# A change to a kernel

A Trainium2 kernel in raw Bass. Each change is traced through the code before it is run; then its result is given, and at the end why.

## The inputs

The reference program's inputs, by name, type and shape:

~~~text
L0_attn_x: float32 [2, 2048, 256]
L0_attn_W_in: float32 [256, 1024]
L0_attn_conv_w: float32 [4, 1, 512]
L0_attn_conv_b: float32 [512]
L0_attn_W_x: float32 [512, 96]
L0_attn_W_dt: float32 [64, 512]
L0_attn_b_dt: float32 [512]
L0_attn_A_log: float32 [512, 16]
L0_attn_D: float32 [512]
L0_attn_W_out: float32 [512, 256]
L0_ffn_gate_w: float32 [15, 256]
L0_ffn_fc1_w: float32 [15, 512, 256]
L0_ffn_fc1_b: float32 [15, 512]
L0_ffn_geglu_mult: float32 [15, 256]
L0_ffn_fc2_w: float32 [15, 256, 256]
L0_ffn_fc2_b: float32 [15, 256]
L0_ffn_s_fc1_w: float32 [1024, 256]
L0_ffn_s_fc1_b: float32 [1024]
L0_ffn_s_geglu_mult: float32 [512]
L0_ffn_s_fc2_w: float32 [256, 512]
L0_ffn_s_fc2_b: float32 [256]
~~~

## The kernel

This version passes the check below. Parts that the changes do not touch are left out, as marked.

~~~python
import concourse.bass as bass
from concourse import mybir
from contextlib import ExitStack
def mamba_moe_block(nc, x, w_in, conv_w, conv_b, w_x, w_dt, b_dt, a_log, d_skip, w_out, gate_w,
                    packs, fc2_b, ident_in, tri_in, prio_in, restart_in, tiles_in, rows_in, out):
    fp32 = mybir.dt.float32
    u32 = mybir.dt.uint32
    ALU = mybir.AluOpType
    ACT = mybir.ActivationFunctionType
    AX = mybir.AxisListType
    P = 128
    B, L, DM = x.shape
    KM = DM // P
    ND = w_out.shape[1]
    DIN = ND * P
# ... lines 16 to 20 left out
    TC = 512
    NT = TC // P
    CPB = L // TC
    NC = B * CPB
    TT = NC * NT
    E = gate_w.shape[2]
    TOPK = 3
    NF = 2
    F = NF * P
    W1, B1, W2, MU = 0, KM * 2 * F, KM * 2 * F + 2 * NF, KM * 2 * F + 2 * NF + NF * DM
    PACK = MU + NF
    ST = 256
    NST = ST // P
    NS = 2
    NG = N // NS
    DAR = 4
    SLOT_TILES = (TOPK * B * L + E * (ST - 1)) // ST
    TILES_IN = tiles_in.shape[1]
    MAXT = B * L // ST
    assert packs.shape[2] == PACK and packs.shape[0] == E + 2 and NC % 2 == 0
    assert SLOT_TILES <= TILES_IN
    xf = x.rearrange("b (t p) d -> p (b t) d", p=P)
    xc = x.rearrange("b (c t p) d -> (b c) p t d", p=P, t=NT)
    outc = out.rearrange("b (c t p) d -> (b c) p t d", p=P, t=NT)
    def dram(name, shape):
        return nc.dram_tensor(name, shape, fp32, kind="Internal").ap()
    bc_dram = dram("bc_rows", [2, 2, N, TC])
    xnT_dram = dram("xn_transposed", [NC, P, KM * TC])
# ... lines 49 to 54 stand in the diff
    xsl = x_slots.rearrange("(g t p) d -> g p t d", p=P, t=NST)
    yr = y_rows[TRASH:TRASH + TOPK * B * L, :].rearrange("(k c t p) d -> k c p t d", k=TOPK, t=NT, p=P)
    ctx = ExitStack()
    with ctx:
        def sb(name, shape, dt=fp32):
            return ctx.enter_context(nc.sbuf_tensor(name, shape, dt))
        def pb(name):
            return ctx.enter_context(nc.psum_tensor(name, [P, 512], fp32))
        def sem(name):
            return ctx.enter_context(nc.semaphore(name))
        ident = sb("ident", [P, P])
        tiles = sb("tiles", [P, TILES_IN])
        rows_of = sb("rows_of", [P, NC * TOPK * NT + 2 * NST])
        win = sb("win", [P, KM, 2 * DIN])
        wx = sb("wx", [P, ND, XD])
        wdt = sb("wdt", [R, DIN])
        wout = sb("wout", [P, ND, DM])
        gw = sb("gw", [P, KM, E])
        cw = sb("cw", [P, ND, TAPS])
        cb = sb("cb", [P, ND])
        bdt = sb("bdt", [P, ND])
        al = sb("al", [P, ND * N])
        am = sb("am", [P, ND * N])
# ... lines 78 to 84 stand in the diff
                             for i in range(4))
        U = [U0, U1]
        gy = [region[:, i * TOPK * NT * DM:(i + 1) * TOPK * NT * DM].rearrange("p (k d) -> p k d", d=DM)
              for i in range(2)]
        scanbuf = sb("scanbuf", [P, 12 * NS * TC])
        tables = [scanbuf[:, i * TT * E:(i + 1) * TT * E] for i in range(14)]
        lgT = [scanbuf[0:E, (14 + i) * TC:(15 + i) * TC] for i in range(2)]
        def group(i):
            return scanbuf[:, i * NS * TC:(i + 1) * NS * TC].rearrange("p (n t) -> p n t", n=NS)
        h = [group(i) for i in range(3)]
        hC = [group(3 + i) for i in range(3)]
        dA = [group(6 + i) for i in range(DAR)]
        se = [group(10)[:, i, :] for i in range(2)]
        sw = [group(11)[:, i, :] for i in range(2)]
        spreadbuf = sb("spreadbuf", [P, 4 * NS * TC])
        Bb = [spreadbuf[:, i * NS * TC:(i + 1) * NS * TC].rearrange("p (n t) -> p n t", n=NS) for i in (0, 1)]
        Cb = [spreadbuf[:, i * NS * TC:(i + 1) * NS * TC].rearrange("p (n t) -> p n t", n=NS) for i in (2, 3)]
        sresT = sb("sresT", [P, NT, 2 * P])
        gT = sb("gT", [P, 2, NT, P])
        early, early2 = sresT[:, :, :].rearrange("p t d -> p (t d)"), gT[:, :, :, :].rearrange("p i t d -> p (i t d)")
        tri, ones = early[:, 0:P], early[:, P:2 * P]
        st = early[:, 2 * P:2 * P + TT * 6]
        lo = 2 * P + TT * 6
        mean, var, dev, rstd, ra, rb = (early[:, lo + i * TT:lo + (i + 1) * TT] for i in range(6))
        top = early[:, lo + 6 * TT:lo + 9 * TT].rearrange("p (k t) -> p k t", k=TOPK)
        prio, restart = early2[:, 0:TT * E], early2[:, TT * E:2 * TT * E]
        big = scanbuf[:, 8 * NS * TC:8 * NS * TC + TILES_IN * E]
        xn_early = [group(8 + i) for i in range(2)]
        comb = sb("comb", [P, TT * (E + 1)])
        cnt = sb("cnt", [P, E])
        one_e = sb("one_e", [P, E])
        incl = sb("incl", [P, E])
        base = sb("base", [P, E])
        tef = sb("tef", [P, TILES_IN])
        te = sb("te", [P, TILES_IN], u32)
        slot = sb("slot", [P, NC * TOPK * NT], u32)
        wk = sb("wk", [P, NC * TOPK * NT])
        ix = [sb(f"ix{i}", [P, TOPK * NT], u32) for i in range(4)]
        xa = sb("xa", [P, 2, NT, DM])
        xnT = [sb(f"xnT{i}", [P, KM, TC]) for i in range(2)]
        xnTs = sb("xnTs", [P, KM, TC])
        xr = sb("xr", [P, ND, HALO + TC])
        xdb = sb("xdb", [XD, TC])
        combT = sb("combT", [E + 1, TC])
        state = sb("state", [P, ND * N])
        wp = [sb(f"wp{i}", [P, PACK]) for i in range(2)]
# ... lines 131 to 137 stand in the diff
        def expert(i, n):
            at = 2 * NST * ROW + i * 512
            return moebuf[:, at:at + 512].rearrange("p (n t) -> p n t", n=n)
        xsT, ys, eact = ([expert(2 * k + i, n) for i in range(2)] for k, n in enumerate((KM, NST, NF)))
        iy = [sb(f"iy{i}", [P, NST], u32) for i in range(4)]
        trash = [rows_of[:, NC * TOPK * NT + i * NST:NC * TOPK * NT + (i + 1) * NST] for i in range(2)]
        y = [pb(f"y{i}") for i in range(4)]
        fh = [pb(f"fh{i}") for i in range(3)]
        po = pb("po")
        dBu, yT = y[0:2], y[2:4]
        s_mark = sem("waits_taken")
        s_const0 = sem("routing_constants_loaded")
        s_const = sem("constants_loaded")
        s_am = sem("decay_exponentiated")
        s_init = sem("constants_set")
        s_made = sem("constants_made")
        s_xq = [sem(f"x_quarter_{i}") for i in range(4)]
        s_v = sem("vector_steps")
        s_bn = sem("row_statistics")
        s_var = sem("variance_ready")
        s_sd = sem("deviation_ready")
        s_xn = sem("xn_ready")
        s_T = sem("xn_transposed_psum")
        s_xnT = sem("xnT_copied")
        s_xts = [sem(f"xnT_stored_{i}") for i in range(2)]
        s_xrs = [sem(f"xn_rows_stored_{i}") for i in range(4)]
        s_rt = sem("routing_done")
# ... lines 165 to 171 left out
        s_zf = sem("slots_zeroed")
# ... lines 173 to 202 left out
        s_t1 = sem("softplus_rounding")
        s_t2 = sem("softplus_corrected")
        s_dl = sem("delta_ready")
        s_du = sem("du_ready")
        s_dA = sem("dA_ready")
        s_dBu = sem("dBu_ready")
        s_h = sem("h_ready")
        s_st = sem("state_kept")
        s_hC = sem("hC_ready")
        s_ns = sem("y_accumulated")
        s_yg = sem("y_gated")
        s_mw = [sem(f"expert_fc1_weights_{i}") for i in range(2)]
        s_mv = [sem(f"expert_fc2_weights_{i}") for i in range(2)]
        s_mx = [sem(f"slot_rows_{i}") for i in range(2)]
        s_mw2 = sem("expert_fc2_scaled")
        s_mT = sem("slot_rows_transposed")
        s_mTc = sem("slot_rowsT_copied")
        s_mf1 = sem("expert_gate_half_ready")
        s_mf2 = sem("expert_up_half_ready")
        s_mg = sem("expert_gelu_ready")
        s_ma = sem("expert_product_ready")
        s_m2 = sem("expert_fc2_ready")
        s_my = sem("slot_out_copied")
        s_mys = [sem(f"slot_out_scattered_{i}") for i in range(2)]
        s_row = sem("row_numbers_staged")
        s_iy = sem("output_rows_made")
        s_gy = [sem(f"rows_gathered_{i}") for i in range(2)]
# ... lines 230 to 235 stand in the diff
        VFRONT = 4
        NQ = NC * 2 * 2 * NG
        LEAD = 3
        side = [("inx", 0, j) for j in range(ND)] + [("xp", 0), ("dt", 0, 0), ("dt", 0, 1)]
        for c in range(NC):
            side += [("dt", c, 2)] + [("back", c - 1, 2)] * (c > 0)
            side += [("dt", c, 3)] + [("back", c - 1, 3)] * (c > 0)
            side += [("out", c - 1, 0), ("out", c - 1, 1)] * (c > 0)
            side += [("inx", c + 1, j) for j in range(ND)] * (c < NC - 1)
            side += [("ct", c), ("res", c, 0), ("res", c, 1), ("res", c, 2), ("res", c, 3), ("back", c, 0)]
            side += [("xp", c + 1), ("dt", c + 1, 0)] * (c < NC - 1) + [("back", c, 1)]
            side += [("dt", c + 1, 1)] * (c < NC - 1)
        side += [("back", NC - 1, 2), ("back", NC - 1, 3), ("out", NC - 1, 0), ("out", NC - 1, 1)]
        before = {job: i for i, job in enumerate(side)}
        def after(*job):
            return before[job] + 1
        def at_least(eng, sem, count):
            if count > 0:
                eng.wait_ge(sem, count)
        def place(q):
            return q // 32, q % 32 // 16, q % 16 // 2, q % 32 // 16 * 2 + q % 2, q // 2
        FIRST, PERIOD = 69, 3
        SHARED, SPERIOD = 2, 8
        SCATTER = 8
        gate_bank = (fh[0], fh[1], fh[2], fh[0])
        up_bank = (fh[1], fh[2], fh[0], fh[1])
        out_bank = (fh[2], fh[0])
# ... lines 263 to 265 left out
        def shared_at(s):
            c, step = divmod(s - SHARED, SPERIOD)
            return (c, step) if 0 <= c < NC else (None, None)
# ... lines 269 to 273 left out
        def over_e(r):
            return r.unsqueeze(2).to_broadcast([P, TT, E])
# ... lines 276 to 284 left out
        def _(sp):
# ... lines 286 to 288 left out
            for i in range(4):
                sp.dma_start(xall[:, i * 8 * DM:(i + 1) * 8 * DM].rearrange("p (t d) -> p t d", d=DM),
                             xf[:, i * 8:(i + 1) * 8, :]).then_inc(s_xq[i], 16)
# ... lines 292 to 361 left out
            for s in range(NQ):
# ... lines 363 to 368 left out
                if tile_at(s, -2) is not None:
# ... lines 370 to 372 left out
                elif tile_at(s, -1) is not None:
                    load_fc2(tile_at(s, -1), weights)
                if tile_at(s, 2) is not None and tile_at(s, 2) + 2 < SLOT_TILES:
# ... lines 376 to 379 left out
                turn, step = divmod(s - SHARED, SPERIOD)
                if step == 5 and 2 <= turn < NC - 1:
                    load_shared_xnT(turn + 1)
                if step == 0 and 1 <= turn <= NC:
                    store_shared(turn - 1)
                if step == 2 and 1 <= turn < NC:
# ... lines 386 to 389 left out
                if unit is not None and unit[0] == 0 and unit[1] == TOPK - 1 and unit[3] == 0:
# ... lines 391 to 427 left out
        def _(pe):
# ... lines 429 to 450 left out
            def rank():
                pe.wait_ge(s_init, INIT)
# ... lines 453 to 455 left out
            def shared_in(c, f, half):
                if half == 0:
                    if f < 2:
                        at_least(pe, s_oc, 2 * c)
                        at_least(pe, s_a, ND * c)
                    elif f == 3:
                        pe.wait_ge(s_g, ND * c + 1)
                    bank = gate_bank[f]
                else:
                    if f < 3:
                        pe.wait_ge(s_g, ND * c + f + 2)
                    else:
                        pe.wait_ge(s_a, ND * c + 1)
                    bank = up_bank[f]
                if c >= 2 and half == 0 and f == 0:
                    pe.wait_ge(s_xsh, (c - 1) * 16)
                src = xnT[c] if c < 2 else xnTs
                ft = f % NF + (0 if half else NF)
                for m in range(KM):
                    mm = pe.matmul(bank[:, :], w1[f // NF][:, m, ft * P:(ft + 1) * P], src[:, m, :],
                                   start=(m == 0), stop=(m == KM - 1))
                mm.then_inc(s_f1, 1)
            def shared_out(c, half, t):
                pe.wait_ge(s_a, ND * c + ND)
                tok = (half * 2 + t) * P
                for f in range(ND):
                    mm = pe.matmul(out_bank[half][:, t * DM:(t + 1) * DM], act[:, f, tok:tok + P],
                                   w2[f // NF][:, f % NF, :], start=(f == 0), stop=(f == ND - 1))
                if t == 1:
                    mm.then_inc(s_o, 1)
# ... lines 486 to 495 left out
            def gate_project(c, i):
                enter("res", c, i)
                lo = DIN + i // 2 * 2 * P
                for t in range(2):
                    tok = (i % 2 * 2 + t) * P
                    for m in range(KM):
                        mm = pe.matmul(po[:, t * 2 * P:(t + 1) * 2 * P], xnT[c % 2][:, m, tok:tok + P],
                                       win[:, m, lo:lo + 2 * P], start=(m == 0), stop=(m == KM - 1))
# ... lines 504 to 527 left out
            def out_project(c, half, t):
# ... lines 529 to 531 left out
                rows = po[:, t * DM:(t + 1) * DM]
                pe.matmul(rows, combT[:, tok:tok + P], b2[:, :], start=True, stop=False)
                for d in range(ND):
                    mm = pe.matmul(rows, gated[:, d, tok:tok + P], wout[:, d, :], start=False, stop=(d == ND - 1))
# ... lines 536 to 546 left out
            def expert_in(i, bank, first, done):
                for f in range(NF):
                    ft = first + f
# ... lines 550 to 582 left out
                for i in range(NS):
                    for t in range(NT):
                        mm = pe.matmul(yT[q % 2][:, t * P:(t + 1) * P], hC[q % 3][:, i, t * P:(t + 1) * P],
                                       ident[:, :], is_transpose=True, start=False, stop=False,
                                       skip_group_check=True)
                mm.then_inc(s_ns, 1)
            for c in range(NC):
                turn_xn(c)
                if c >= 1:
                    logits(c - 1)
                if c >= 2:
                    turn_logits(c - 2)
                if c == 2:
                    pe.wait_ge(s_const, NCONST)
                if 2 <= c < 2 + ND:
                    in_project(0, c - 2)
            logits(NC - 1)
            turn_logits(NC - 2)
            turn_logits(NC - 1)
            x_project(0, 0)
            x_project(0, 1)
            step_project(0, 0)
            step_project(0, 1)
            rank()
            pe.wait_ge(s_rkc, 1)
            pe.wait_ge(s_made, 1 + ND)
            pe.wait_ge(s_ws2, 2)
            for s in range(NQ):
# ... lines 611 to 616 stand in the diff
                    step_project(c, 3)
                elif r in (1, 3) and c > 0:
                    turn_back(c - 1, 2 + r // 2)
                elif r in (4, 5, 6, 7) and c > 0:
                    out_project(c - 1, (r - 4) // 2, r % 2)
                elif r in (8, 9, 10, 11) and c + 1 < NC:
                    in_project(c + 1, r - 8)
                elif r == 12:
                    turn_weights(c)
                elif r == 13:
                    gate_project(c, 0)
                elif r == 17:
                    gate_project(c, 2)
                elif r == 19:
                    turn_back(c, 0)
                elif r in (20, 21) and c + 1 < NC:
                    x_project(c + 1, r - 20)
                elif r == 22 and c + 1 < NC:
                    step_project(c + 1, 0)
                elif r == 23:
# ... lines 637 to 651 stand in the diff
                    expert_out(tile_at(s, 4))
                if tile_at(s, 2) is not None:
                    expert_up(tile_at(s, 2))
                if tile_at(s, -1) is not None:
                    turn_rows(tile_at(s, -1))
                if r == 14:
                    gate_project(c, 1)
                elif r == 18:
                    gate_project(c, 3)
            state_sum(NQ - 2)
            state_sum(NQ - 1)
            for s in range(NQ, FIRST + PERIOD * (SLOT_TILES - 1) + 5):
                if tile_at(s, 4) is not None:
                    expert_out(tile_at(s, 4))
                if tile_at(s, 2) is not None:
                    expert_up(tile_at(s, 2))
            turn_back(NC - 1, 2)
            turn_back(NC - 1, 3)
            for half in range(2):
                out_project(NC - 1, half, 0)
                out_project(NC - 1, half, 1)
        @block.scalar
# ... lines 674 to 683 stand in the diff
                    sa.wait_ge(s_lgT, c - 1)
                    sa.wait_ge(s_xts[c % 2], (c // 2 - 1) * 16)
                dst = xnT[c] if c < 2 else xn_early[c % 2]
                for m in range(KM):
                    sa.activation(dst[:, m, :], y[2 * (c % 2) + m][:, :], ACT.Copy).then_inc(s_xnT, 1)
                if c >= 2:
                    sa.wait_ge(s_xnT, (c + 1) * KM)
                    sa.dma_start(xnT_dram[c].rearrange("p (k t) -> p k t", k=KM), dst).then_inc(s_xts[c % 2], 16)
            def copy_logits(c):
                sa.wait_ge(s_lgT, c + 1)
                at_least(sa, s_lgf, c - 1)
                sa.activation(lgT[c % 2], fh[c % 2][0:E, :], ACT.Copy).then_inc(s_lgTc, 1)
            def exp_and_log():
                sa.preload_act_table_set("natural_log_exp_and_others")
            def take_inx(c, j):
                sa.wait_ge(s_sf, after("inx", c, j))
                sa.wait_ge(s_halo, c + 1)
                if c < 2:
                    sa.wait_ge(s_xrs[c], 32)
                    sa.wait_ge(s_T, 2 * c + 2)
                sa.activation(xr[:, j, HALO:], po[:, :], ACT.Copy)
                at_least(sa, s_ns, 32 * (c - 2) + 18)
                at_least(sa, s_du, (c - 1) * ND)
                sa.activation(U[c % 2][:, j, :], po[:, :], ACT.Identity, scale=cw[:, j, HALO:TAPS],
                              bias=cb[:, j:j + 1]).then_inc(s_sv, 1)
            def silu_u(c, j):
                sa.wait_ge(s_tap, c * ND * HALO + (5, 6, 11, 12)[j])
                sa.activation(U[c % 2][:, j, :], U[c % 2][:, j, :], ACT.Silu).then_inc(s_u, 1)
            def silu_gate(c, i):
                sa.wait_ge(s_sf, after("res", c, i))
                at_least(sa, s_yg, 2 * (2 * c + i // 2))
                if c == 0 and i == 0:
                    sa.wait_ge(s_rt, 1)
                half = i % 2
                sa.activation(sresT[:, 2 * half:2 * half + 2, :], po[:, :].rearrange("p (t d) -> p t d", t=2),
# ... lines 719 to 724 stand in the diff
                sa.activation(combT[:, :], po[0:E + 1, :], ACT.Copy).then_inc(s_sv, 1)
            def take_xp(c):
                sa.wait_ge(s_sf, after("xp", c))
                at_least(sa, s_bcd, c * 16)
                sa.activation(xdb[:, :], po[0:XD, :], ACT.Copy).then_inc(s_sv, 1)
            def softplus_split(c, d):
                m = c * ND + d
                sa.wait_ge(s_sf, after("dt", c, d))
                at_least(sa, s_t2, m - 1)
                sa.activation(se[d % 2], po[:, :], ACT.Abs, bias=bdt[:, d:d + 1]).then_inc(s_ab, 1)
                at_least(sa, s_dA, 32 * (c - 1) + 16 * (d // 2) + 14 + d % 2 + 1)
                at_least(sa, s_du, m - ND + 1)
                if c == 0:
                    sa.wait_ge(s_xrs[2], 32)
                sa.activation(delta[:, d, :], po[:, :], ACT.Relu, bias=bdt[:, d:d + 1]).then_inc(s_sv, 1)
            def softplus_exp(c, d):
                sa.wait_ge(s_ab, c * ND + d + 1)
                sa.activation(se[d % 2], se[d % 2], ACT.Exp, scale=-1.0).then_inc(s_ex, 1)
            def softplus_sum(c, d):
                m = c * ND + d
                sa.wait_ge(s_ex, m + 1)
                at_least(sa, s_l, m - 1)
                at_least(sa, s_t1, m - 1)
                sa.activation(sw[d % 2], se[d % 2], ACT.Identity, bias=1.0).then_inc(s_w, 1)
            def softplus_log(c, d):
                sa.wait_ge(s_w, c * ND + d + 1)
                at_least(sa, s_dBu, 2 * (32 * (c - 1) + 16 * (d // 2) + 14 + d % 2 + 1))
# ... lines 752 to 770 left out
                for f in range(NF):
                    e = sa.activation(w2[i % 2][:, f, :], w2[i % 2][:, f, :], ACT.Copy,
                                      scale=wp[i % 2][:, MU + f:MU + f + 1])
                e.then_inc(s_mw2, 1)
            def gelu(i):
                sa.wait_ge(s_mf1, i + 1)
                at_least(sa, s_m2, i - 1)
                for f in range(NF):
                    e = sa.activation(eact[i % 2][:, f, :], fh[1][:, f * ST:(f + 1) * ST], ACT.Gelu,
                                      bias=wp[i % 2][:, B1 + NF + f:B1 + NF + f + 1])
                e.then_inc(s_mg, 1)
                exp_and_log()
            def copy_out(i):
                sa.wait_ge(s_m2, i + 1)
                at_least(sa, s_mys[i % 2], i // 2 * NST * 16)
                sa.activation(ys[i % 2][:, :, :], fh[0][:, :].rearrange("p (t d) -> p t d", d=DM), ACT.Copy)\
                    .then_inc(s_my, 1)
            def shared_gelu(c, f):
                sa.wait_ge(s_f1, 8 * c + f + 1)
                at_least(sa, s_o, 2 * c)
                sa.activation(act[:, f, :], gate_bank[f][:, :], ACT.Gelu,
                              bias=wp[f // NF][:, B1 + NF + f % NF:B1 + NF + f % NF + 1]).then_inc(s_g, 1)
            for c in range(NC):
                copy_xnT(c)
                if c >= 1:
                    copy_logits(c - 1)
                if 2 <= c < 2 + ND:
                    if c == 2:
# ... lines 799 to 807 stand in the diff
            sa.wait_ge(s_lsub, 1)
            sa.activation(tables[1], tables[1], ACT.Exp).then_inc(s_lexp, 1)
            sa.activation(am[:, :], al[:, :], ACT.Exp).then_inc(s_am, 1)
            take_xp(0)
            for d in range(2):
                softplus_split(0, d)
            for d in range(2):
                softplus_exp(0, d)
            for d in range(2):
                softplus_sum(0, d)
            for d in range(2):
                softplus_log(0, d)
            sa.wait_ge(s_made, 1 + ND)
            sa.wait_ge(s_rt, 1)
            for q in range(LEAD):
                decay(q)
            for s in range(NQ):
                c, r = s // 32, s % 32
                if s + LEAD < NQ:
                    decay(s + LEAD)
                sc, step = shared_at(s)
                if step == 1:
                    for f in range(ND):
                        shared_gelu(sc, f)
                    exp_and_log()
                if tile_at(s, 0) is not None:
                    copy_rowsT(tile_at(s, 0))
                if tile_at(s, 1) is not None:
                    gelu(tile_at(s, 1))
                if tile_at(s, 5) is not None:
                    copy_out(tile_at(s, 5))
                if tile_at(s, 2) is not None:
# ... lines 840 to 884 left out
                    if c + 1 < NC:
                        softplus_exp(c + 1, 0)
                elif r == 24 and c + 1 < NC:
                    softplus_split(c + 1, 1)
                    softplus_sum(c + 1, 0)
                elif r == 25 and c + 1 < NC:
                    softplus_log(c + 1, 0)
                    softplus_exp(c + 1, 1)
                elif r == 26 and c + 1 < NC:
                    softplus_sum(c + 1, 1)
                elif r == 27 and c + 1 < NC:
                    softplus_log(c + 1, 1)
            for s in range(NQ, FIRST + PERIOD * (SLOT_TILES - 1) + 6):
                if tile_at(s, 5) is not None:
                    copy_out(tile_at(s, 5))
                if tile_at(s, 2) is not None:
                    scale_fc2(tile_at(s, 2))
            take_back(NC - 1, 2)
            take_back(NC - 1, 3)
            for q in range(2):
                sa.wait_ge(s_mys[q], SLOT_TILES // 2 * NST * 16)
            sa.wait_ge(s_yg, NC * ND)
            for c, q, turn in pairs(sa):
                sa.wait_ge(s_ga, c - 1 + CR)
                plain(sa)
                for k in range(TOPK):
                    sa.dma_start(gy[q][:, k * NT:(k + 1) * NT, :], yr[k, bass.ds(c, 1)]
# ... lines 912 to 929 stand in the diff
                        gp.wait_ge(s_st2[j], (turn + 1) * 16)
                    at_least(gp, s_sc[j], turn * (TOPK * NT * 16) + k * (NT * 16))
                    gp.tensor_copy(ix[j][:, k * NT:(k + 1) * NT], slot[:, lo:lo + NT]).then_inc(s_row, 1)
                    gp.tensor_copy(stage[j][:, :, DM], rows_of[:, lo:lo + NT]).then_inc(s_row, 1)
                    gp.wait_ge(s_row, 2 * unit + 2)
                for t in (2 * half, 2 * half + 1):
                    gp.indirect_dma_start(x_slots[:, :],
                                          bass.IndirectOffsetOnAxis(ix[j][:, k * NT + t:k * NT + t + 1], 0),
                                          stage[j][:, t, :], None).then_inc(s_sc[j], 16)
            def keep(q):
                c, p, g, d, k = place(q)
                at = d * N + g * NS
                gp.tensor_copy(state[:, at:at + NS], h[q % 3][:, :, TC - 1]).then_inc(s_st, 1)
            def read_out(q):
                c, p, g, d, k = place(q)
                if q % 2 == 0:
                    gp.wait_ge(s_C[k % 2], (k // 2 + 1) * 16)
                at_least(gp, s_ns, q - 2)
                if q + 1 < NQ:
                    gp.wait_ge(s_dBu, 2 * q + 4)
                gp.tensor_tensor(hC[q % 3], h[q % 3], Cb[k % 2], ALU.mult).then_inc(s_hC, 1)
            def scatter(i, t):
                if t == 0:
                    gp.wait_ge(s_my, i + 1)
                    gp.wait_ge(s_iy, i + 1)
                gp.indirect_dma_start(y_rows[:, :], bass.IndirectOffsetOnAxis(iy[i % 4][:, t:t + 1], 0),
                                      ys[i % 2][:, t, :], None).then_inc(s_mys[i % 2], 16)
            for q in range(NQ):
                gp.wait_ge(s_h, 2 * q + 2)
# ... lines 959 to 961 left out
                if scatter_at(q) is not None:
                    spread(*scatter_at(q))
                if tile_at(q, 6) is not None:
                    scatter(tile_at(q, 6), 0)
                elif tile_at(q, 7) is not None:
                    scatter(tile_at(q, 7), 1)
            for s in range(NQ, FIRST + PERIOD * (SLOT_TILES - 1) + 8):
                if tile_at(s, 6) is not None:
                    scatter(tile_at(s, 6), 0)
                elif tile_at(s, 7) is not None:
                    scatter(tile_at(s, 7), 1)
        @block.vector
        def _(dv):
# ... lines 975 to 995 left out
            def scan(q, i):
# ... lines 997 to 1001 left out
                first = c % CPB == 0
                if not first:
                    dv.wait_ge(s_st, kept(q - 32))
                dv.tensor_tensor_scan(h[q % 3][:, i, :], dA[q % DAR][:, i, :], dBu[i][:, :],
                                      0.0 if first else state[:, at:at + 1], ALU.mult, ALU.add).then_inc(s_h, 1)
            def tap(c, j, k):
# ... lines 1008 to 1013 left out
                dv.scalar_tensor_tensor(out=U[c % 2][:, j, :], in0=xr[:, j, k:k + TC], scalar=cw[:, j, k:k + 1],
                                        in1=U[c % 2][:, j, :], op0=ALU.mult, op1=ALU.add).then_inc(s_tap, 1)
            def keep_halo(c):
                dv.wait_ge(s_tap, (c + 1) * ND * HALO)
                if (c + 1) % CPB:
                    dv.tensor_copy(xr[:, :, 0:HALO], xr[:, :, TC:TC + HALO]).then_inc(s_halo, 1)
# ... lines 1020 to 1044 left out
            def add_out(c, half):
                dv.wait_ge(s_sf, after("out", c, half))
                dv.wait_ge(s_xa[1], (c + 1) * 16)
                rows = xa[:, 1, 2 * half:2 * half + 2, :]
                dv.tensor_tensor(rows, rows, po[:, :].rearrange("p (t d) -> p t d", d=DM), ALU.add).then_inc(s_sv, 1)
# ... lines 1050 to 1059 left out
            def add_shared(c, half):
                dv.wait_ge(s_o, 2 * c + half + 1)
                dv.wait_ge(s_xa[0], (c + 1) * 16)
                rows = xa[:, 0, 2 * half:2 * half + 2, :]
                dv.tensor_tensor(rows, rows, out_bank[half][:, :].rearrange("p (t d) -> p t d", d=DM), ALU.add)\
# ... lines 1065 to 1075 left out
            for i in range(4):
                dv.wait_ge(s_xq[i], 16)
# ... lines 1078 to 1099 left out
                    row = xall[:, bass.ds(j * DM, DM)]
                    dv.tensor_scalar(row, row, mean[:, bass.ds(j, 1)], rstd[:, bass.ds(j, 1)], ALU.subtract,
                                     ALU.mult).then_inc(s_xn, 1)
            dv.wait_ge(s_const, NCONST)
            for d in range(ND):
                dv.tensor_scalar(dskip[:, d, :], ident[:, :], dsk[:, d:d + 1], None, ALU.mult).then_inc(s_made, 1)
            dv.wait_ge(s_ws, 32)
            def scale_w2(i, inc_sem):
                for f in range(NF):
                    m = dv.tensor_scalar(w2[i][:, f, :], w2[i][:, f, :], wp[i][:, MU + f:MU + f + 1], None, ALU.mult)
                m.then_inc(inc_sem, 1)
            for i in range(2):
                scale_w2(i, s_ws2)
            sc, lg, sm, mask = (by_tile(tables[i]) for i in range(4))
            oh = [by_tile(tables[4 + k]) for k in range(TOPK)]
            eq, tot, inc, exc, pos = (tables[7 + i] for i in range(5))
            pr = by_tile(prio)
            def choose(k):
                left = sm if k else sc
                fr.chain(dv.tensor_reduce(top[:, k, :], left, AX.X, ALU.max))
                fr.chain(dv.tensor_tensor(by_tile(eq), left, over_e(top[:, k, :]), ALU.is_equal))
                fr.chain(dv.tensor_tensor(by_tile(eq), by_tile(eq), pr, ALU.mult))
                fr.chain(dv.tensor_reduce(rb[:, :], by_tile(eq), AX.X, ALU.max))
                fr.chain(dv.tensor_tensor(oh[k], by_tile(eq), over_e(rb[:, :]), ALU.is_equal))
                fr.chain(dv.scalar_tensor_tensor(out=tables[2], in0=tables[4 + k], scalar=-2.0,
                                                 in1=tables[2] if k else tables[0], op0=ALU.mult, op1=ALU.add))
            for pair in (0, 2):
                for k in range(HALO):
                    tap(0, pair, k)
                    tap(0, pair + 1, k)
            keep_halo(0)
            dv.wait_ge(s_lgf, NC)
            fr.chain(dv.tensor_copy(tables[0], fh[2][:, 0:TT * E]))
            dv.sem_inc(s_lgc, 1)
            fr.chain(dv.tensor_reduce(ra[:, :], sc, AX.X, ALU.max))
            dv.tensor_tensor(lg, sc, over_e(ra[:, :]), ALU.subtract).then_inc(s_lsub, 1)
            dv.wait_ge(s_lexp, 1)
            fr.chain(dv.tensor_reduce(ra[:, :], lg, AX.X, ALU.add))
            fr.chain(dv.reciprocal(rb[:, :], ra[:, :]))
            fr.chain(dv.tensor_tensor(sc, lg, over_e(rb[:, :]), ALU.mult))
            choose(0)
            choose(1)
            choose(2)
            dv.tensor_scalar(tables[3], tables[2], 0.0, None, ALU.is_lt).then_inc(s_mask, 1)
            fr.chain(dv.tensor_tensor(ra[:, :], top[:, 0, :], top[:, 1, :], ALU.add))
            fr.chain(dv.tensor_tensor(ra[:, :], ra[:, :], top[:, 2, :], ALU.add))
            fr.chain(dv.tensor_scalar(ra[:, :], ra[:, :], 1e-20, None, ALU.add))
            fr.chain(dv.reciprocal(rb[:, :], ra[:, :]))
            wk4 = wk[:, :].rearrange("p (c k t) -> p k c t", k=TOPK, t=NT)
            for k in range(TOPK):
                fr.done(dv.tensor_tensor(wk4[:, k], top[:, k, :].rearrange("p (c t) -> p c t", t=NT),
                                         rb[:, :].rearrange("p (c t) -> p c t", t=NT), ALU.mult))
            fr.chain(dv.tensor_tensor(by_tile(eq), sc, mask, ALU.mult))
            fr.chain(dv.tensor_tensor(comb[:, :].rearrange("p (t e) -> p t e", e=E + 1)[:, :, 0:E], by_tile(eq),
                                      over_e(rb[:, :]), ALU.mult))
            for d in range(2):
                rounding(0, d)
            for d in range(2):
                corrected(0, d)
            for d in range(2):
                add_log(0, d)
# ... lines 1161 to 1174 left out
            fr.chain(dv.tensor_tensor(cmp, n_e.to_broadcast([P, E, MAXT]),
                                      tef[:, 0:MAXT].unsqueeze(1).to_broadcast([P, E, MAXT]), ALU.is_gt))
# ... lines 1177 to 1180 left out
            fr.chain(dv.tensor_tensor(exc.rearrange("p (e t) -> p e t", e=E), exc.rearrange("p (e t) -> p e t", e=E),
                                      base[:, :].unsqueeze(2).to_broadcast([P, E, TT]), ALU.add))
            fr.chain(dv.tensor_tensor(by_tile(pos), exc.rearrange("p (e t) -> p t e", e=E),
                                      by_tile(pos), ALU.add))
            slot4 = slot[:, :].rearrange("p (c k t) -> p k c t", k=TOPK, t=NT)
            for k in range(TOPK):
                fr.chain(dv.tensor_tensor(by_tile(eq), by_tile(pos), oh[k], ALU.mult))
                fr.chain(dv.tensor_reduce(ra[:, :], by_tile(eq), AX.X, ALU.add))
                dv.tensor_copy(slot4[:, k], ra[:, :].rearrange("p (c t) -> p c t", t=NT)).then_inc(s_slot, 1)
                dv.wait_ge(s_slot, k + 1)
            big3 = big[:, :].rearrange("p (g e) -> p g e", e=E)
            fr.chain(dv.tensor_tensor(big3, tiles[:, :].unsqueeze(2).to_broadcast([P, TILES_IN, E]),
                                      incl[:, :].unsqueeze(1).to_broadcast([P, TILES_IN, E]), ALU.is_ge))
            fr.chain(dv.tensor_reduce(tef[:, :], big3, AX.X, ALU.add))
            dv.tensor_scalar(te[:, :], tef[:, :], float(E - 1), None, ALU.min).then_inc(s_slot, 1)
            dv.sem_inc(s_rt, 1)
            dv.wait_ge(s_am, 1)
            dv.tensor_scalar(am[:, :], am[:, :], -1.0, None, ALU.mult).then_inc(s_made, 1)
            for q in range(NQ):
                c, r = q // 32, q % 32
                drive(q, 0)
                drive(q, 1)
                scan(q, 0)
                scan(q, 1)
                sc, step = shared_at(q)
                if step in (2, 3):
                    shared_product(sc, 2 * step - 4)
                    shared_product(sc, 2 * step - 3)
                elif step in (5, 7):
                    add_shared(sc, step // 2 - 2)
                if tile_at(q, 3) is not None:
# ... lines 1212 to 1219 stand in the diff
                    output_rows(tile_at(q, 1))
                if r == 3:
                    rounding(c, 2)
                elif r == 4:
                    corrected(c, 2)
                elif r == 5:
                    add_log(c, 2)
                    rounding(c, 3)
                elif r == 6:
                    make_du(c, 2)
                    corrected(c, 3)
                elif r == 7:
                    add_log(c, 3)
                elif r == 8:
                    make_du(c, 3)
                elif c + 1 < NC:
                    if r in (10, 11, 12):
                        tap(c + 1, 0, r - 10)
                        tap(c + 1, 1, r - 10)
                    elif r in (13, 14, 15):
                        tap(c + 1, 2, r - 13)
                        tap(c + 1, 3, r - 13)
                    elif r == 16 and c + 2 < NC:
                        keep_halo(c + 1)
                    elif r == 25:
                        rounding(c + 1, 0)
                    elif r == 26:
                        corrected(c + 1, 0)
                    elif r == 27:
                        add_log(c + 1, 0)
                        rounding(c + 1, 1)
                    elif r == 28:
                        make_du(c + 1, 0)
                        corrected(c + 1, 1)
                    elif r == 29:
# ... lines 1255 to 1260 stand in the diff
            gate(NC - 1, 2)
            gate(NC - 1, 3)
            add_out(NC - 1, 0)
            add_out(NC - 1, 1)
            for c, q, turn in pairs(dv):
                dv.wait_ge(s_xa[q], (turn + (1 + NC)) * 16)
                dv.wait_ge(s_gy[q], (turn + 1) * (TOPK * 16))
                for k in range(TOPK):
                    if k:
                        dv.wait_ge(s_gv, c * ((TOPK - 1) * NT) + k * NT)
                    for t in range(NT):
                        row = xa[:, q, t, :]
                        m = dv.scalar_tensor_tensor(out=row, in0=gy[q][:, k * NT + t, :],
                                                    scalar=wk[:, bass.ds(c * (TOPK * NT) + k * NT + t, 1)], in1=row,
                                                    op0=ALU.mult, op1=ALU.add)
                        if k < TOPK - 1:
                            m.then_inc(s_gv, 1)
                        elif t == NT - 1:
                            m.then_inc(s_ga, 1)
def kernel(**inputs):
    import numpy as _np
    import concourse.bacc as _bacc
    from concourse import mybir as _mybir
    from concourse.bass_utils import run_bass_kernel_spmd as _run
    a = {k[3:]: _np.asarray(v) for k, v in inputs.items()}
    P = 128
    E = a["ffn_gate_w"].shape[0]
    DM = a["attn_x"].shape[2]
# ... lines 1289 to 1292 left out
    def half(m, lo, axis=0):
        return _np.take(m, range(lo, lo + F), axis=axis)
# ... lines 1295 to 1297 left out
    mult = [m for m in a["ffn_geglu_mult"]]
    fc2 = [m for m in a["ffn_fc2_w"]]
    for lo in range(0, FS, F):
        fc1.append(_np.concatenate([half(s1, lo), half(s1, FS + lo)]))
        fc1_b.append(_np.concatenate([half(s1b, lo), half(s1b, FS + lo)]))
        mult.append(half(a["ffn_s_geglu_mult"], lo))
        fc2.append(half(a["ffn_s_fc2_w"], lo, 1))
# ... lines 1305 to 1310 left out
    T = a["attn_x"].shape[0] * a["attn_x"].shape[1] // P
    restart = _np.ones((P, E, T), _np.float32)
    restart[:, :, 0] = 0
    TOPK, NT, TRASH = 3, 4, 512
    p, c, k, t = _np.ogrid[:P, :T // NT, :TOPK, :NT]
    rows = _np.concatenate([(TRASH + k * T * P + (c * NT + t) * P + p).reshape(P, -1),
                            _np.arange(P)[:, None] + P * _np.arange(TRASH // P)], 1).astype(_np.float32)
    data = {
# ... lines 1319 to 1329 left out
        "rows": rows,
# ... lines 1331 to 1341 left out
~~~

## The check

Each version is built for the chip and then run in the instruction-level simulator with its race detector on. The run must end, and the outputs must be finite and agree with the reference within bounds. A version can fail by a data race, a semaphore race, a deadlock, NaN or inf, wrong values, a read of memory that it has not written, or a refusal by the build. The simulator fills memory that was never written with NaN and refuses most reads of bytes that still belong to an earlier tile. The race detector takes semaphore waits and drains, with what follows from them, as order. Queue order serves between TensorE's matmuls and transposes, except in the row-tile case below; on another engine it does not order a compute instruction's write after an earlier compute instruction's read, whatever the distance. It also counts as data races, when nothing orders them, two engines on one PSUM bank and 32-partition quadrant, reads included; two matmuls from different row tiles of one tiling mode into one bank and quadrant; and two Pool instructions in which different Q7 cores both read or both write the same 16 partitions, the cores being counted from each operand's start partition. A wait on an engine's compute instruction covers its earlier compute instructions. Most reads of SBUF or PSUM bytes last written under another tensor's name are refused, padding included.

## Change 1, to the kernel above

~~~diff
--- before.py
+++ after.py
@@ -49,6 +49,7 @@
     xn_dram = dram("xn_rows", [NC, P, NT * DM])
     part = dram("partial_sums", [NC, P, NT * DM])
     ROW = DM + 1
+    ZR = ND * TC // ROW
     TRASH = 2 * ST
     x_slots = dram("slot_inputs", [SLOT_TILES * ST, ROW])
     y_rows = dram("expert_outputs", [TRASH + TOPK * B * L, DM])
@@ -78,7 +79,6 @@
         dsk = sb("dsk", [P, ND])
         dskip = sb("dskip", [P, ND, P])
         b2 = sb("b2", [E + 1, DM])
-        zero = sb("zero", [P, ROW])
         region = sb("region", [P, TT * DM])
         xall = region
         U0, U1, delta, du = (region[:, i * ND * TC:(i + 1) * ND * TC].rearrange("p (d t) -> p d t", d=ND)
@@ -131,7 +131,9 @@
         w1 = [w[:, W1:B1].rearrange("p (k f) -> p k f", k=KM) for w in wp]
         w2 = [w[:, W2:MU].rearrange("p (k f) -> p k f", k=NF) for w in wp]
         act = sb("act", [P, ND, TC])
-        gated = sb("gated", [P, ND, TC])
+        gatedbuf = sb("gatedbuf", [P, ND * TC])
+        gated = gatedbuf[:, :].rearrange("p (d t) -> p d t", d=ND)
+        zero = gatedbuf[:, 0:ZR * ROW].rearrange("p (r d) -> p r d", d=ROW)
         moebuf = sb("moebuf", [P, 4 * NT * ROW])
         stage = [moebuf[:, i * NT * ROW:(i + 1) * NT * ROW].rearrange("p (t d) -> p t d", d=ROW) for i in range(4)]
         xs = [moebuf[:, i * NST * ROW:(i + 1) * NST * ROW].rearrange("p (t d) -> p t d", d=ROW) for i in range(2)]
@@ -230,6 +232,7 @@
         s_ga = sem("gathered_added")
         s_gv = sem("gathered_steps")
         ROWS = SLOT_TILES * ST // P
+        fills = [(lo, min(ZR, ROWS - lo)) for lo in range(0, ROWS, ZR)]
         CR = 2 * ND
         NCONST = 15 * 16
         INIT = 4
@@ -611,6 +614,15 @@
                 c, r = s // 32, s % 32
                 if s >= 2:
                     state_sum(s - 2)
+                sc, step = shared_at(s)
+                if step in (0, 1):
+                    shared_in(sc, 2 * step, 0)
+                    shared_in(sc, 2 * step + 1, 0)
+                elif step in (2, 3):
+                    shared_in(sc, 2 * step - 4, 1)
+                    shared_in(sc, 2 * step - 3, 1)
+                elif step is not None:
+                    shared_out(sc, step // 2 - 2, step % 2)
                 if r == 0:
                     step_project(c, 2)
                 elif r == 2:
@@ -637,15 +649,6 @@
                     turn_back(c, 1)
                 elif r == 24 and c + 1 < NC:
                     step_project(c + 1, 1)
-                sc, step = shared_at(s)
-                if step in (0, 1):
-                    shared_in(sc, 2 * step, 0)
-                    shared_in(sc, 2 * step + 1, 0)
-                elif step in (2, 3):
-                    shared_in(sc, 2 * step - 4, 1)
-                    shared_in(sc, 2 * step - 3, 1)
-                elif step is not None:
-                    shared_out(sc, step // 2 - 2, step % 2)
                 if tile_at(s, 0) is not None:
                     expert_gate(tile_at(s, 0))
                 if tile_at(s, 4) is not None:
@@ -674,10 +677,6 @@
         def _(sa):
             sa.wait_ge(s_var, 1)
             sa.activation(dev[:, :], var[:, :], ACT.Sqrt).then_inc(s_sd, 1)
-            slots_by_p = x_slots.rearrange("(p r) d -> p r d", p=P)
-            def zero_fill(first, rows):
-                sa.dma_start(slots_by_p[:, first:first + rows, :], zero[:, :].unsqueeze(1).to_broadcast([P, rows, ROW]))\
-                    .then_inc(s_zf, 16)
             def copy_xnT(c):
                 sa.wait_ge(s_T, c + 1)
                 if c >= 4:
@@ -719,6 +718,8 @@
                               ACT.Silu).then_inc(s_sv, 1)
             def take_back(c, d):
                 sa.wait_ge(s_sf, after("back", c, d))
+                if c == 0 and d == 0:
+                    sa.wait_ge(s_zf, len(fills) * 16)
                 sa.activation(gated[:, d, :], po[:, :], ACT.Copy).then_inc(s_sv, 1)
             def take_weights(c):
                 sa.wait_ge(s_sf, after("ct", c))
@@ -799,9 +800,6 @@
                         sa.wait_ge(s_const, NCONST)
                     take_inx(0, c - 2)
             copy_logits(NC - 1)
-            sa.wait_ge(s_init, INIT)
-            for i in range(4):
-                zero_fill(i * (ROWS // 4), ROWS // 4)
             for j in range(ND):
                 silu_u(0, j)
             exp_and_log()
@@ -912,18 +910,24 @@
                                  .rearrange("a p t d -> (a p) t d")).then_inc(s_gy[q], 16)
         @block.gpsimd
         def _(gp):
-            gp.memset(zero[:, :], 0.0).then_inc(s_init, 1)
+            gp.memset(gatedbuf[:, :], 0.0).then_inc(s_init, 1)
             gp.memset(ones[:, :], 1.0).then_inc(s_init, 1)
             gp.memset(one_e[:, :], 1.0).then_inc(s_init, 1)
             gp.memset(comb[:, :], 1.0).then_inc(s_init, 1)
             gp.sem_inc(s_ga, CR)
+            for i in range(4):
+                gp.wait_ge(s_xq[i], 16)
+            gp.wait_ge(s_init, INIT)
+            slots_by_p = x_slots.rearrange("(p r) d -> p r d", p=P)
+            for lo, n in fills:
+                gp.dma_start(slots_by_p[:, lo:lo + n, :], zero[:, 0:n, :]).then_inc(s_zf, 16)
             def spread(turn, k, j, half):
                 c = turn * 4 + j
                 lo = c * (TOPK * NT) + k * NT
                 unit = turn * (4 * TOPK) + k * 4 + j
                 if half == 0:
                     if unit == 0:
-                        gp.wait_ge(s_zf, 4 * 16)
+                        gp.wait_ge(s_zf, len(fills) * 16)
                     if turn == 0:
                         gp.wait_ge(s_slot, k + 1)
                     if k == 0:
@@ -1212,8 +1216,6 @@
                     expert_product(tile_at(q, 3))
                 if r in (0, 1) and c > 0:
                     gate(c - 1, 2 + r)
-                elif r in (5, 7) and c > 0:
-                    add_out(c - 1, r // 2 - 2)
                 elif r in (16, 17):
                     gate(c, r - 16)
                 if tile_at(q, 1) is not None:
@@ -1255,6 +1257,8 @@
                         add_log(c + 1, 1)
                     elif r == 30:
                         make_du(c + 1, 1)
+                if r in (5, 7) and c > 0:
+                    add_out(c - 1, r // 2 - 2)
             for s in range(NQ, FIRST + PERIOD * (SLOT_TILES - 1) + 4):
                 if tile_at(s, 3) is not None:
                     expert_product(tile_at(s, 3))
~~~

### Trace

1. The hunks in order.
   - `ZR = ND * TC // ROW` is added, and the tensor `zero` [P, ROW] goes.
   - `gated` becomes a view of `gatedbuf` [P, ND*TC]. `zero` is a view of its first ZR*ROW columns.
   - `fills` lists pairs (lo, n) over ROWS.
   - PE: the shared-expert block moves ahead of the side jobs of the same step.
   - ACT: `zero_fill` goes. `take_back(0, 0)` gains a wait on `s_zf`. `sa.wait_ge(s_init, INIT)` and the four fills go.
   - Pool: it memsets `gatedbuf`, waits on `s_xq[0..3]` and `s_init`, then issues the fills. `spread` waits for `len(fills) * 16`.
   - DVE: `add_out` moves to the end of steps r = 5 and 7.

2. Shapes. `xnT` copies use banks y[2*(c%2)+m], and the `xall` quarters hold 8 tiles each, which fits KM = 2, DM = 256, TT = 32 and NC = 8. The shared loops over f in 0..3 give ND = 4. So ROW = 257 and ZR = 2048 // 257 = 7, and the view takes 1799 of 2048 columns. With ROWS = 124, for example, `fills` runs (0,7), (7,7), ..., (119,5), which is 18 entries. `min(ZR, ROWS - lo)` makes the last end exactly at ROWS. Source `zero[:, 0:n, :]` and destination `slots_by_p[:, lo:lo + n, :]` agree in shape, and partitions are in dim 0 of the SBUF side. All columns read were written by the memset under the name `gatedbuf`.

3. Is the memset ordered before the fill DMAs? Queue order alone would not do. `gp.wait_ge(s_init, INIT)` needs 4, and exactly four Pool memsets each increment by one, so it closes. The waits on `s_xq` depend on SP loads with no Pool input, so they cannot cycle.

4. Does `take_back` overwrite `gated` while a fill still reads it? The first printed writer in ACT order is `take_back(0, 0)`, now behind `sa.wait_ge(s_zf, len(fills) * 16)`. That is the full total (288 in the example). The Trainium skill says only the full DMA increment means the data landed, and the full total cannot be met early even with many DMAs sharing the semaphore. Later `take_back` calls follow that wait on ACT. `spread` uses the same total before it scatters into `x_slots`. Closed.

5. Does the PE move deadlock? At r = 4 the shared step is 2: `shared_in(.., 1)` needs `s_g` counts from ACT step 1, and ACT gets there after side jobs of earlier steps. At r = 5, step 3 needs `s_a` of ND*c+1, which DVE gives at r = 4. At r = 6, `shared_out` needs ND*c+ND, given by `shared_product(sc, 2)` and `(sc, 3)` at DVE r = 5, which still stand ahead of the moved `add_out`. Shared work uses fh banks and side jobs use `po`, and the last shared step is s = 65, before FIRST = 69. No cycle appears.

6. Does the moved `add_out` deadlock? At r = 5 it now follows `add_log(c, 2)` and `rounding(c, 3)`; at r = 7, `add_log(c, 3)`. These need ACT softplus from PE jobs at r = 0 and r = 2. PE's out jobs at r = 4..7 are what `add_out` itself awaits, and nothing before them awaits `add_out` of the same half. At c = 7 the separate `if r in (5, 7) and c > 0` still runs, since it stands outside the `elif c + 1 < NC` chain. The exact ACT lines (840 to 884) are left out; the printed pattern for d = 0 and 1 puts the log two steps ahead of its `add_log`. No cycle is visible.

7. What else did the removed ACT wait carry? It required all four memsets, not only `zero`. After it ACT ran `activation(tables[1], ..., ACT.Exp).then_inc(s_lexp, 1)`, and DVE executes `dv.wait_ge(s_lexp, 1)`. So formerly: Pool memset of `comb` -> `s_init` -> ACT -> `s_lexp` -> DVE. Which DVE accesses depended on that?

8. `gp.memset(comb[:, :], 1.0)` writes [P, TT*(E+1)]. DVE later writes `comb[:, :].rearrange("p (t e) -> p t e", e=E + 1)[:, :, 0:E]`, the same bytes except the last column of each tile. Which wait orders the two now? Printed DVE waits before that write are `s_xq`, `s_const`, `s_ws`, `s_lgf` at NC, `s_lexp`, and those inside `tap`. `s_lgf` comes from PE's `turn_logits`, and PE takes `s_init` only in `rank()`, issued after both final `turn_logits` calls and the `step_project` calls. So `s_lgf` carries nothing from Pool.

9. Could ACT still carry it to `s_lexp`? Before that Exp, ACT's printed waits are `s_var`, `s_T`, `s_lgT`, `s_sf`, `s_halo`, `s_xrs`, `s_tap`, `s_const` and `s_lsub`; none is a Pool memset count. The new `s_zf` wait sits in `take_back(0, 0)`, far later in the scan loop. `s_rt` comes after the `comb` write on DVE itself.

10. Could `one_e` and `ones` fail likewise? PE's `rank` waits for INIT itself, and results returning from PE to DVE would carry that order. The DVE use of `one_e` lies in left-out lines. `rank` is too late for `comb`, since `comb` is written ahead of those lines. Left-out DVE lines 1078 to 1099 hold row statistics; whether a wait on `s_init` stands there cannot be seen.

11. Weighing. The buffer aliasing, fill counts and both reorderings close. What stays open is the write of `comb` by DVE after the Pool memset: the removed `sa.wait_ge(s_init, INIT)` was the only printed chain, and off TensorE the detector takes only waits and drains, with what follows from them, however much time lies between. It would be met in the routing phase, before the scan loop. The forecast is a data race on `comb`, with the left-out statistics lines as the remaining doubt.

Verdict before the run: it fails with a data race (chance of passing: 32 in 100).

### Result

The version failed with a data race.

~~~text
RaceCondition: Single-core race (core 0)
WRITE(comb) without proper synchronization with prior op WRITE(comb) which is Pool instruction #8, but this WRITE is only synchronized with Pool instructions through #4.
Prior Instruction I-10684 :  PL Memset out=[dt.float32@comb_set:[[512, 128], [1, 512]]] mode=Const constant=1065353216  update:S[constants_set]++1
Current Instruction I-13476 : DVE TensorTensor wait:S[vector_steps]>=38 out=[dt.float32@comb_set:[[512, 128], [16, 32], [1, 15]]] in=[dt.float32@scanbuf_set+3360:[[12288, 128], [1, 480]], dt.float32@sresT_set+608:[[1024, 128], [1, 32], [0, 15]]] op=AluOpType.mult  update:S[vector_steps]++1
~~~

## Trying a fix

Steps 7 to 11 found this: I-10684 is the Pool memset of `comb`, Pool #8, and I-13476 the DVE write of 15 of each 16 columns, synchronized with Pool only through #4. DVE needs its own `s_init` wait; `rank()` and `take_back` keep theirs.

~~~diff
--- before.py
+++ after.py
@@ -1138,4 +1138,5 @@
             fr.chain(dv.tensor_reduce(ra[:, :], sc, AX.X, ALU.max))
             dv.tensor_tensor(lg, sc, over_e(ra[:, :]), ALU.subtract).then_inc(s_lsub, 1)
+            dv.wait_ge(s_init, INIT)
             dv.wait_ge(s_lexp, 1)
             fr.chain(dv.tensor_reduce(ra[:, :], lg, AX.X, ALU.add))
~~~

The count of 4 is reached only after all four Pool memsets, so the later DVE write of `comb` is ordered after its memset. Those memsets stand ahead of every Pool wait, hence no cycle, and no total changes. The remaining risk is a fault that the stop in the routing phase hid: the `gatedbuf` fills or the moved `shared_in` and `add_out`, whose neighbours are partly left out. The trace's printed chains close for these. Chance of passing: 85 in 100.

The patched version passed the check.

The pass confirms that DVE's `s_init` wait closes the race, and it shows no further fault; the patched version was not run on a chip. The patch cures: `comb` is the last of the four memsets, so nothing below INIT would cover it. It gives up only DVE's freedom to go on past the softmax's subtraction before the memsets end. "`rank()` and `take_back` keep theirs" is half wrong: `take_back` waits on `s_zf`, not `s_init`.

## Why change 1 failed

The deciding rule comes from the check as the message applies it: a write on one engine needs a wait, or a chain of waits, that covers an earlier write of the same bytes on another. Before the change that chain ran through ACT's `sa.wait_ge(s_init, INIT)` and on to DVE through `s_lexp`.

The Trainium skill's architecture page says the engines run independently and that unsynchronised access is a real hazard. A late memset would turn routing weights into 1.0, but it stands near the head of Pool's queue, so harm on a chip is unclear and was not run.

The trace in hindsight. Steps 7 to 9 decided it and reached the real cause. Two lists are incomplete. Step 8, "Printed DVE waits before that write are", omits the `s_tap` wait in `keep_halo(0)`. Step 9, "Before that Exp, ACT's printed waits are", omits `s_xts`, `s_xnT` and `s_lgf`. None of these is a memset count, so both conclusions stand.

The example sizes recount: 512 columns give E = 15, SLOT_TILES = 62, ROWS = 124, 18 fills and a total of 288.

Step 6 leaned on left-out ACT lines, and steps 10 and 11 left the statistics lines open. The message settles that no wait there covers `comb`. The pass of the patched version shows that in the simulator the fills, the buffer sharing and both moves together raise no fault; no run tested any of them alone.

To carry over. When a wait is removed with the work it guarded, list every other increment that wait covered and follow later semaphores from that engine: another engine may have been ordered through it, as DVE was here through `s_lexp`.
